# A change to a kernel

A Trainium2 kernel in Tile for eight cores. Each change is traced through the code before it is run; then its result is given, and at the end why.

## The inputs

From the reference program:

~~~python
kernel_name = 'mk_adaln_d1_jaxref_r4_0a29e5'
_drawn_inputs = setup_float32
def setup_float32(seed: int=0):
    np.random.seed(seed)
    _w = jnp.asarray
    def _L0_attn_setup():
        import jax, jax.numpy as jnp
        import numpy as np
        B, C, L = (64, 128, 1024)
        key = jax.random.key(0)
        x = jax.random.normal(key, (B, C, L), dtype=jnp.float32)
        return {'x': x}
    _L0_attn_in = _L0_attn_setup()
    def _L0_ffn_setup():
        import jax, jax.numpy as jnp
        import numpy as np
        D_MODEL = 1024
        D_FF = 2752
        key = jax.random.key(0)
        k1, k2, k3, k4 = jax.random.split(key, 4)
        x = jax.random.normal(k1, (2, 512, D_MODEL), dtype=jnp.float32)
        W_gate = jax.random.normal(k2, (D_FF, D_MODEL), dtype=jnp.float32) * D_MODEL ** (-0.5)
        W_up = jax.random.normal(k3, (D_FF, D_MODEL), dtype=jnp.float32) * D_MODEL ** (-0.5)
        W_down = jax.random.normal(k4, (D_MODEL, D_FF), dtype=jnp.float32) * D_FF ** (-0.5)
        return {'x': x, 'W_gate': W_gate, 'W_up': W_up, 'W_down': W_down}
    _L0_ffn_in = _L0_ffn_setup()
    _L0_c = _w((lambda *s: np.random.randn(*s).astype(np.float32) * 0.05)(2, 1024))
    _L0_wmod = _w((lambda *s: np.random.randn(*s).astype(np.float32) * 0.05)(1024, 6 * 1024) * 1024 ** (-0.5))
    _d = {'L0_attn_x': _L0_attn_in['x'], 'L0_ffn_W_gate': _L0_ffn_in['W_gate'], 'L0_ffn_W_up': _L0_ffn_in['W_up'], 'L0_ffn_W_down': _L0_ffn_in['W_down'], 'L0_c': _L0_c, 'L0_wmod': _L0_wmod}
    _x0 = _d['L0_attn_x']
    _d['L0_attn_x'] = jax.random.normal(jax.random.fold_in(jax.random.key(0), 1), (2, 2048, 1024), dtype=_x0.dtype)
    del _x0
    return _d
def setup_float32(seed=0):
    import zlib
    import numpy as np
    out = dict(_drawn_inputs(seed))
    spreads = {}
    factors = {}
    for name, (base, spread) in spreads.items():
        noise = np.random.default_rng([zlib.crc32(name.encode()), seed]).standard_normal(out[name].shape)
        drawn = base * np.exp(spread * noise) if base else spread * noise
        out[name] = jnp.asarray(drawn.astype(out[name].dtype))
    for name, factor in factors.items():
        out[name] = (out[name] * factor).astype(out[name].dtype)
    return out
def setup_inputs():
    return {k: jnp.asarray(v).astype(jnp.bfloat16) for k, v in setup_float32(0).items()}
~~~

## The kernel

This version passes the check below.

~~~python
import numpy as np
import concourse.bass as bass
import concourse.tile as tile
from concourse import mybir
from concourse.masks import make_identity
from concourse.replica_groups import get_cc_xor_peer_info
ALL = ("core_a", "core_b", "hbm")
BF = mybir.dt.bfloat16
F32 = mybir.dt.float32
ACTF = mybir.ActivationFunctionType
ALU = mybir.AluOpType
GROUPS = [list(range(8))]
NB = 8
NJ = 21
LEFT = 64
CHUNKS = [[0, 1, 2, 3, 4], [5, 6, 7, 8, 9], [10, 11, 12, 13, 14], [15, 16, 17, 18, 19, 20, 21]]
WDCH = [list(range(0, 11)), list(range(11, 22))]
def input_shard_spec():
    return {
        "L0_attn_x": (None, ALL, None),
        "L0_ffn_W_gate": (None, ALL),
        "L0_ffn_W_up": (None, ALL),
        "L0_ffn_W_down": (ALL, None),
    }
def kernel(tc, ins, outs):
    nc = tc.nc
    x_d = ins["L0_attn_x"]
    wg_d = ins["L0_ffn_W_gate"]
    wu_d = ins["L0_ffn_W_up"]
    wd_d = ins["L0_ffn_W_down"]
    c_d = ins["L0_c"]
    wm_d = ins["L0_wmod"]
    out = outs[0]
    sel_d = nc.inline_tensor(np.tile(np.eye(4, dtype=np.float32), (8, 1)), name="sel_tab")
    hl_d = nc.inline_tensor(np.kron(np.eye(8), np.tile(np.eye(2), (2, 1))).astype(np.float32), name="hl_tab")
    big = tc.tile_pool(name="big", bufs=1)
    per = tc.tile_pool(name="per", bufs=1)
    wrk = tc.tile_pool(name="wrk", bufs=3)
    with big as big, per as per, wrk as wrk, tc.tile_pool(name="drp", bufs=1, space=bass.MemoryType.DRAM) as drp:
        A0 = 0
        B0 = 45056
        C0 = B0 + 47104
        D0 = C0 + 22528
        E0 = D0 + 5120
        F0 = E0 + 8192
        H20 = F0 + 11008
        X10 = H20 + 8192
        XK0 = X10 + 8192
        def tl(pool, shape, dt, name, **k):
            return pool.tile(shape, dt, name=name, **k)
        ch_cols = [sum(256 if j < NJ else 128 for j in ch) for ch in CHUNKS]
        ch_off = [A0, A0 + 20480, B0, B0 + 20480]
        V, SC, GP, PE = nc.vector, nc.scalar, nc.gpsimd, nc.tensor
        SC.preload_act_table_set("natural_log_exp_and_others")
        c_sb = tl(per, [16, 128], BF, "c_sb")
        SC.dma_start(c_sb[:], c_d[:, :].rearrange("b (k p) -> (b k) p", p=128))
        sel = tl(per, [32, 4], F32, "sel")
        hl = tl(per, [32, 16], F32, "hl")
        selb = tl(per, [32, 4], BF, "selb")
        SC.dma_start(sel[:], sel_d[:, :])
        SC.dma_start(hl[:], hl_d[:, :])
        pid = nc.sync.partition_id()
        xs = tl(big, [128, 4, 1024], BF, "xs", offset=B0)
        for i in (0, 2, 1, 3):
            nc.sync.dma_start(xs[:, i, :], x_d[i // 2, (i % 2) * 128:(i % 2 + 1) * 128, :])
        wm = [tl(big, [128, 8, 384], BF, f"wm{h}", offset=B0 + 8192 + 6144 * h) for h in range(2)]
        def load_wm(h):
            for u in range(2):
                nc.sync.dma_start(
                    wm[h][:, 4 * u:4 * u + 4, :],
                    wm_d[512 * u:512 * (u + 1), bass.ds(pid * 384 + 3072 * h, 384)].rearrange("(k p) c -> p k c", p=128))
        NE = 10
        wgu_e = [tl(big, [128, NE * 128], BF, f"w_e{u}", offset=D0 + 2560 * u) for u in range(2)]
        LT = (NJ - NE) * 128 + 128
        wgu_l = [tl(big, [128, LT], BF, f"w_l{u}", offset=B0 + 20480 + 3072 * u) for u in range(2)]
        wd_sb = tl(big, [128, 2752], BF, "wd_sb", offset=B0 + 28672)
        def load_early(j0, j1):
            for w_sb, w_d in zip(wgu_e, (wg_d, wu_d)):
                v = w_d[0:NJ * 128, :].rearrange("(p j) d -> p j d", j=NJ)
                nc.sync.dma_start(w_sb[:, j0 * 128:j1 * 128].rearrange("p (j d) -> p j d", d=128), v[:, j0:j1, :])
        def load_late():
            for w_sb, w_d in zip(wgu_l, (wg_d, wu_d)):
                v = w_d[0:NJ * 128, :].rearrange("(p j) d -> p j d", j=NJ)
                nc.sync.dma_start(w_sb[:, 0:(NJ - NE) * 128].rearrange("p (j d) -> p j d", d=128), v[:, NE:NJ, :])
                nc.sync.dma_start(w_sb[0:LEFT, (NJ - NE) * 128:], w_d[NJ * 128:2752, :])
            nc.sync.dma_start(wd_sb[:], wd_d[:, :])
        load_wm(0)
        load_early(0, 5)
        load_wm(1)
        load_early(5, NE)
        ident = tl(per, [128, 128], BF, "ident")
        make_identity(nc, ident[:])
        oh = tl(per, [128, 32], BF, "oh")
        V.memset(oh[:], 0.0)
        V.memset(oh[:, 0:1], 1.0)
        ones = tl(per, [128, 128], BF, "ones")
        V.memset(ones[:], 1.0 / 1024.0)
        epst = tl(per, [128, 1], F32, "epst")
        V.memset(epst[:], 1e-5)
        stage = [tl(big, [128, ch_cols[i]], BF, f"stage{i}", offset=F0 + 2560 * i) for i in range(4)]
        stage_d = [tl(per, [128, 11, 128], BF, f"stage_d{i}") for i in range(2)]
        V.memset(stage_d[1][:, 10, :], 0.0)
        x1T = tl(big, [128, NB, 512], BF, "x1T", offset=X10)
        h2 = tl(big, [128, NB, 512], BF, "h2", offset=H20)
        strow = tl(big, [128, 2, 1280], BF, "strow", offset=B0 + 36864)
        K1 = tl(per, [128, 3, 8], F32, "K1")
        K2 = tl(per, [128, 3, 8], F32, "K2")
        K3 = tl(per, [128, 3, 8], F32, "K3")
        K4 = tl(per, [128, 3, 8], F32, "K4")
        GP.memset(K2[:, 2, :], 0.0)
        GP.memset(K3[:, 0, :], 0.0)
        def w_block(u, j):
            if j < NE:
                return wgu_e[u][:, j * 128:(j + 1) * 128]
            if j < NJ:
                return wgu_l[u][:, (j - NE) * 128:(j - NE + 1) * 128]
            return wgu_l[u][0:LEFT, (NJ - NE) * 128:]
        def chunk_groups(i, alloc, evac):
            blocks = []
            off = 0
            for j in CHUNKS[i]:
                for u in range(2):
                    n = 128 if j < NJ else LEFT
                    blocks.append((off, n, w_block(u, j), ident[0:n, 0:n]))
                    off += n
            def one(grp):
                pt = alloc([128, 1024], BF, "ptw")
                o0 = grp[0][0]
                for (o, m, src, idn) in grp:
                    PE.transpose(pt[:, o - o0:o - o0 + m], src, idn)
                e = grp[-1][0] + grp[-1][1]
                evac(stage[i][:, o0:e], pt[:, 0:e - o0])
            return [lambda g=blocks[n:n + 6]: one(g) for n in range(0, len(blocks), 6)]
        def wd_groups(i, alloc, evac):
            js = WDCH[i]
            def one(g):
                grp = js[g:g + 6]
                pt = alloc([128, 8, 128], BF, "ptd")
                for k, j in enumerate(grp):
                    if j < NJ:
                        src = wd_sb[:, 0:NJ * 128].rearrange("p (q j) -> p j q", j=NJ)[:, j, :]
                        PE.transpose(pt[:, k, :], src, ident[:])
                    else:
                        PE.transpose(pt[0:LEFT, k, :], wd_sb[:, NJ * 128:2752], ident[:])
                full = [j for j in grp if j < NJ]
                evac(stage_d[i][:, g:g + len(full), :], pt[:, 0:len(full), :])
                if len(full) < len(grp):
                    evac(stage_d[i][0:LEFT, g + len(full), :], pt[0:LEFT, len(full), :])
            return [lambda g=g: one(g) for g in range(0, 11, 6)]
        wgu = [None] * 4
        def send_chunk(i):
            wgu[i] = tl(big, [128, 8, ch_cols[i]], BF, f"wgu{i}", offset=ch_off[i])
            with tc.collective(replica_groups=GROUPS, shared_outs=[wgu[i][:]], sems=1, stream=f"w{i % 2}") as cc:
                inc = cc.remote_dma_broadcast_einops(wgu[i][:], stage[i][:], remote_sem=cc.sems[0], repeat="R p f -> S p R f")
                cc.wait_inc(cc.sems[0], inc, acquire=[wgu[i][:]])
        psA = tc.tile_pool(name="psA", bufs=1, space=bass.MemoryType.PSUM)
        ET = mybir.EngineType
        sched = tc.manual_schedule(engines={ET.PE, ET.DVE, ET.Activation})
        sched.__enter__()
        with psA as ps:
            def trt(shape, dt, name):
                return tl(ps, shape, dt, name, tag="tr", bufs=2)
            def rowt(name):
                return tl(ps, [128, 512], F32, name, tag="row", bufs=2)
            def xbt(name):
                return tl(ps, [128, 512], F32, name, tag="xb", bufs=4)
            z = tl(big, [128, 4, 1024], BF, "z", offset=B0 + 20480)
            mv = tl(per, [128, 4, 2], F32, "mv")
            rs = tl(per, [128, 4], F32, "rs")
            junk = tl(big, [128, 1024], BF, "junk", offset=C0 + 20480)
            nm = tl(per, [128, 2], F32, "nm")
            qaa = tl(big, [128, 2, 1024], BF, "qaa", offset=C0)
            qab = tl(big, [128, 2, 1024], BF, "qab", offset=C0 + 4096)
            qbb = tl(big, [128, 2, 1024], BF, "qbb", offset=C0 + 8192)
            st = [tl(per, [128, 2, 6], F32, f"st{i}") for i in range(4)]
            def bn(i, h):
                V.bn_stats(st[i][:, h, :], xs[:, i, 512 * h:512 * (h + 1)])
            def aggr(i):
                V.bn_aggr(mv[:, i, :], st[i][:].rearrange("p a b -> p (a b)"))
            def rstd(i, sc=1.0):
                SC.activation(rs[:, i:i + 1], mv[:, i, 1:2], ACTF.Ln, bias=epst[:], scale=sc)
                SC.activation(rs[:, i:i + 1], rs[:, i:i + 1], ACTF.Exp, scale=-0.5)
            def zap(i):
                V.tensor_scalar(z[:, i, :], xs[:, i, :], mv[:, i, 0:1], rs[:, i:i + 1], op0=ALU.subtract, op1=ALU.mult)
            sp = [xbt("sp0"), xbt("sp1"), xbt("sp2")]
            def tsum(g, t, src):
                w = 512 if g < 4 else 256
                for h in range(1024 // w):
                    c = 32 * (g if g < 4 else h)
                    dst = (sp[h] if g < 4 else sp[2])[c:c + 32, 0:w]
                    PE.matmul(dst, oh[:], src[:, t, w * h:w * (h + 1)], start=(t == 0), stop=(t == 1), tile_position=(0, c))
            cT = tl(per, [128, 16], F32, "cT")
            th = tl(per, [128, 16], F32, "th")
            scT = tl(per, [128, 2, 16], BF, "scT")
            ps_c = trt([128, 16], BF, "ps_c")
            PE.transpose(ps_c[:], c_sb[:], ident[0:16, 0:16])
            bn(0, 0)
            bn(0, 1)
            aggr(0)
            SC.activation(junk[:], xs[:, 2, :], ACTF.Copy, accum_out=nm[:, 0:1])
            rstd(0)
            SC.activation(th[:], ps_c[:], ACTF.Exp, scale=-1.0)
            bn(1, 0)
            V.tensor_scalar(nm[:, 1:2], nm[:, 0:1], -1.0 / 1024.0, None, op0=ALU.mult)
            V.tensor_scalar(mv[:, 2, 0:1], nm[:, 0:1], 1.0 / 1024.0, None, op0=ALU.mult)
            SC.activation(junk[:], xs[:, 2, :], ACTF.Square, bias=nm[:, 1:2], accum_out=mv[:, 2, 1:2])
            bn(1, 1)
            aggr(1)
            V.tensor_copy(cT[:], ps_c[:])
            GP.tensor_scalar(th[:], th[:], 1.0, None, op0=ALU.add)
            zap(0)
            V.reciprocal(th[:], th[:])
            GP.tensor_tensor(th[:], th[:], cT[:], op=ALU.mult)
            GP.tensor_copy(scT[:, 0, :], th[:])
            GP.tensor_tensor(scT[:, 1, :], th[:], scT[:, 0, :], op=ALU.subtract)
            rstd(2, 1.0 / 1024.0)
            rstd(1)
            bn(3, 0)
            zap(2)
            GP.tensor_tensor(qbb[:, 0, :], z[:, 2, :], z[:, 2, :], op=ALU.mult)
            bn(3, 1)
            aggr(3)
            zap(1)
            SC.activation(qaa[:, 0, :], z[:, 0, :], ACTF.Square)
            rstd(3)
            SC.activation(qaa[:, 1, :], z[:, 1, :], ACTF.Square)
            V.tensor_tensor(qab[:, 0, :], z[:, 0, :], z[:, 2, :], op=ALU.mult)
            zap(3)
            V.tensor_tensor(qab[:, 1, :], z[:, 1, :], z[:, 3, :], op=ALU.mult)
            SA, CA, GA = range(3)
            scv = scT[:].rearrange("p u (b k) -> p (u b) k", k=8)
            def mod_rows(h):
                pm = rowt(f"pm{h}")
                for k in range(8):
                    PE.matmul(pm[0:4, 0:384], scv[:, :, k], wm[h][:, k, :], start=(k == 0), stop=(k == 7))
                row = tl(per, [4, 384], F32, f"modrow{h}")
                SC.copy(row[:], pm[0:4, 0:384])
                G = tl(per, [32, 384], F32, f"modG{h}")
                with tc.collective(replica_groups=GROUPS, shared_outs=[G[:]], sems=1, stream=f"mod{h}") as cc:
                    inc = cc.remote_dma_broadcast_einops(G[:], row[:], remote_sem=cc.sems[0], repeat="R b f -> S (R b) f")
                    cc.wait_inc(cc.sems[0], inc, acquire=[G[:]])
                return G
            def mod_cols(h, G, alloc):
                pc = alloc(f"pc{h}")[:, 0:48].rearrange("p (j c) -> p j c", j=3)
                for j in range(3):
                    PE.matmul(pc[:, j, :], G[:, j * 128:(j + 1) * 128], hl[:], start=True, stop=True)
                m = tl(per, [128, 2, 3, 8], F32, f"mod{h}")
                for b in range(2):
                    V.tensor_copy(
                        m[:, b].rearrange("p c k -> p (c k)").rearrange("p (r j) -> p r j", j=3),
                        pc.rearrange("p j (r b) -> p b r j", b=2)[:, b])
                return m
            za, zb = z[:, 0:2, :], z[:, 2:4, :]
            warm = trt([128, 512], F32, "warm")
            for _ in range(24):
                PE.matmul(warm[:, 0:128], ident[:], ident[:], start=True, stop=True)
            tsum(3, 0, za)
            tsum(2, 0, zb)
            G0 = mod_rows(0)
            V.tensor_tensor(qbb[:, 1, :], z[:, 3, :], z[:, 3, :], op=ALU.mult)
            tsum(0, 0, qaa)
            tsum(3, 1, za)
            tsum(1, 0, qab)
            tsum(0, 1, qaa)
            tsum(2, 1, zb)
            tsum(1, 1, qab)
            tsum(4, 0, qbb)
            tsum(4, 1, qbb)
            for i, w in enumerate((512, 512, 256)):
                cs = slice(512 * i, 512 * i + w)
                SC.copy(strow[:, 0, cs], sp[i][:, 0:w])
                V.tensor_tensor(strow[:, 1, cs], sp[i][:, 0:w], strow[:, 0, cs], op=ALU.subtract)
            stG = tl(big, [32, 2, 1280], BF, "stG", offset=E0)
            with tc.collective(replica_groups=GROUPS, shared_outs=[stG[:]], sems=1, stream="stat") as cc:
                inc = cc.remote_dma_broadcast_einops(
                    stG[:].rearrange("p u f -> p (u f)"), strow[0:128:32].rearrange("p u f -> p (u f)"),
                    remote_sem=cc.sems[0], repeat="R q f -> S (R q) f")
                cc.wait_inc(cc.sems[0], inc, acquire=[stG[:]])
            for f in chunk_groups(0, trt, SC.copy):
                f()
            send_chunk(0)
            def clamp(eng, dst, src, shape):
                m = tl(wrk, shape, F32, "cl_m", tag="cl_m")
                s = tl(wrk, shape, F32, "cl_s", tag="cl_s")
                eng.scalar_tensor_tensor(m[:], src, -1.0, src, op0=ALU.mult, op1=ALU.max)
                eng.tensor_scalar(m[:], m[:], 0.25, None, op0=ALU.max)
                eng.tensor_scalar(s[:], src, 0.0, 2.0, op0=ALU.is_ge, op1=ALU.mult)
                eng.scalar_tensor_tensor(dst, s[:], -1.0, m[:], op0=ALU.add, op1=ALU.mult)
            NP = 4
            dg = tl(big, [128, 2, NB, 128], BF, "dg", offset=B0 + 8192)
            xb = [None] * NB
            def base_x(k):
                xb[k] = trt([128, 512], F32, f"xb{k}") if k in (2, 3) else xbt(f"xb{k}")
                for i in range(4):
                    PE.matmul(xb[k][:, i * 128:(i + 1) * 128], xs[:, i, k * 128:(k + 1) * 128], ident[:], start=(i == 0), stop=False,
                              skip_group_check=True)
            def base_g(k):
                for b in range(2):
                    PE.matmul(xb[k][:, 256 * b:256 * (b + 1)], dg[:, b, k, :], hT[:, k, 256 * b:256 * (b + 1)], start=False,
                              stop=(k >= 6), skip_group_check=True)
            V.tensor_copy(selb[:], sel[:])
            mod = mod_cols(0, G0, rowt)
            A1 = tl(per, [128, 2, 8], F32, "A1")
            V.tensor_scalar(A1[:], mod[:, :, CA, :], 1.0, None, op0=ALU.add)
            g1 = tl(per, [128, 2, 8], F32, "g1")
            gg = tl(per, [128, 2, 8], F32, "gg")
            clamp(V, g1[:], mod[:, :, GA, :], [128, 2, 8])
            V.tensor_scalar(gg[:], g1[:], 2.0, None, op0=ALU.mult)
            Aa, Ab, sa_, sb_ = A1[:, 0, :], A1[:, 1, :], mod[:, 0, SA, :], mod[:, 1, SA, :]
            GP.tensor_tensor(K1[:, 0, :], Aa, Aa, op=ALU.mult)
            GP.tensor_tensor(K1[:, 1, :], Aa, Ab, op=ALU.mult)
            GP.tensor_tensor(K1[:, 2, :], Ab, Ab, op=ALU.mult)
            GP.tensor_tensor(K2[:, 1, :], Aa, sb_, op=ALU.mult)
            GP.tensor_tensor(K3[:, 1, :], Ab, sa_, op=ALU.mult)
            hT = tl(big, [128, NB, 512], BF, "hT", offset=B0 + 28672)
            Dt = tl(big, [128, NB, 256], BF, "Dt", offset=C0 + 12288)
            def h_blocks(blk, eng, mid=None):
                pt = trt([128, 2, 512], BF, "ptz")
                for u in range(2):
                    for i in range(4):
                        PE.transpose(pt[:, u, i * 128:(i + 1) * 128], z[:, i, (blk + u) * 128:(blk + u + 1) * 128], ident[:])
                for u in range(2):
                    k = blk + u
                    for b in range(2):
                        hs = slice(256 * b, 256 * b + 256)
                        if eng is SC:
                            SC.activation(hT[:, k, hs], pt[:, u, hs], ACTF.Identity,
                                          bias=mod[:, b, SA, k:k + 1], scale=A1[:, b, k:k + 1])
                        else:
                            V.tensor_scalar(hT[:, k, hs], pt[:, u, hs], A1[:, b, k:k + 1], mod[:, b, SA, k:k + 1],
                                            op0=ALU.mult, op1=ALU.add)
                    if u == 0 and mid is not None:
                        mid()
            def dmake(k):
                V.tensor_tensor(Dt[:, k, :], hT[:, k, 256:512], hT[:, k, 0:256], op=ALU.subtract)
            def dgmake(eng, k):
                for b in range(2):
                    eng.tensor_scalar(dg[:, b, k, :], ident[:], gg[:, b, k:k + 1], None, op0=ALU.mult)
            V.scalar_tensor_tensor(K2[:, 0, :], Aa, 2.0, sa_, op0=ALU.mult, op1=ALU.mult)
            V.scalar_tensor_tensor(K3[:, 2, :], Ab, 2.0, sb_, op0=ALU.mult, op1=ALU.mult)
            V.scalar_tensor_tensor(K4[:, 0, :], sa_, 2048.0, sa_, op0=ALU.mult, op1=ALU.mult)
            V.scalar_tensor_tensor(K4[:, 1, :], sa_, 2048.0, sb_, op0=ALU.mult, op1=ALU.mult)
            V.scalar_tensor_tensor(K4[:, 2, :], sb_, 2048.0, sb_, op0=ALU.mult, op1=ALU.mult)
            h_blocks(6, SC)
            h_blocks(0, V)
            for k in (0, 1):
                base_x(k)
            for k in (0, 1):
                dgmake(GP, k)
            for k in (6, 7):
                GP.tensor_tensor(Dt[:, k, :], hT[:, k, 256:512], hT[:, k, 0:256], op=ALU.subtract)
            for k in (2, 3):
                dgmake(GP, k)
            ps_q = rowt("ps_q")[:, 0:40].rearrange("p (q k) -> p q k", k=8)
            E = tl(per, [128, 2, 2, 8], F32, "E")
            h_blocks(2, SC)
            for blk in range(NB):
                for u in range(2):
                    PE.matmul(ps_q[:, 0:4, blk], stG[:, u, blk * 128:(blk + 1) * 128], selb[:], start=(u == 0), stop=(u == 1))
            for v in range(2):
                for u in range(2):
                    PE.matmul(ps_q[:, 4, v:8:2], stG[:, u, 1024 + v * 128:1024 + (v + 1) * 128], selb[:], start=(u == 0), stop=(u == 1))
            T = tl(per, [128, 4, 3, 8], F32, "T")
            S3 = tl(per, [128, 3, 8], F32, "S3")
            M = tl(per, [128, 2, 8], F32, "M")
            kap = tl(per, [128, 2, 8], F32, "kap")
            QAA, QAB, ZA_, ZB_, QBB = 0, 1, 3, 2, 4
            for p, q in enumerate((QAA, QAB, QBB)):
                V.tensor_tensor(T[:, 0, p, :], ps_q[:, q, :], K1[:, p, :], op=ALU.mult)
            for t, (q, K) in enumerate(((ZA_, K2), (ZB_, K3))):
                V.tensor_tensor(T[:, 1 + t], K[:], ps_q[:, q:q + 1, :].to_broadcast([128, 3, 8]), op=ALU.mult)
            V.tensor_tensor(T[:, 0], T[:, 0], K4[:], op=ALU.add)
            V.tensor_tensor(T[:, 1], T[:, 1], T[:, 2], op=ALU.add)
            dgmake(V, 6)
            V.tensor_tensor(S3[:], T[:, 0], T[:, 1], op=ALU.add)
            dmake(0)
            V.tensor_tensor(M[:], S3[:, 0:2, :], S3[:, 1:3, :], op=ALU.max)
            dmake(1)
            V.tensor_tensor(E[:, 0], S3[:, 0:2, :], M[:], op=ALU.subtract)
            V.tensor_tensor(E[:, 1], S3[:, 1:3, :], M[:], op=ALU.subtract)
            h_blocks(4, SC, lambda: SC.activation(E[:], E[:], ACTF.Exp, scale=float(2048.0 ** -0.5)))
            base_g(0)
            base_g(1)
            base_x(6)
            base_g(6)
            G1 = mod_rows(1)
            base_x(7)
            dgmake(V, 7)
            base_g(7)
            dmake(2)
            V.tensor_tensor(M[:], E[:, 0], E[:, 1], op=ALU.add)
            V.reciprocal(M[:], M[:])
            dmake(3)
            V.tensor_tensor(M[:], M[:], g1[:], op=ALU.mult)
            dgmake(V, 4)
            V.tensor_tensor(kap[:, 0, :], E[:, 1, 0, :], M[:, 0, :], op=ALU.mult)
            V.scalar_tensor_tensor(kap[:, 1, :], E[:, 0, 1, :], -1.0, M[:, 1, :], op0=ALU.mult, op1=ALU.mult)
            dk = tl(big, [128, 2, 6, 128], BF, "dk", offset=C0)
            def kapmm(k):
                for b in range(2):
                    V.tensor_scalar(dk[:, b, k, :], ident[:], kap[:, b, k:k + 1], None, op0=ALU.mult)
                    PE.matmul(xb[k][:, 256 * b:256 * (b + 1)], dk[:, b, k, :], Dt[:, k, :], start=False, stop=True,
                              skip_group_check=True)
                SC.copy(x1T[:, k, :], xb[k][:])
            def stt(k):
                for b in range(2):
                    V.scalar_tensor_tensor(x1T[:, k, 256 * b:256 * (b + 1)], Dt[:, k, :], kap[:, b, k:k + 1],
                                           xb[k][:, 256 * b:256 * (b + 1)], op0=ALU.mult, op1=ALU.add)
            sqs = {k: tl(big, [128, 512], BF, f"sq{k}", offset=C0 + 4096 + 1024 * k) for k in range(8)}
            def square(eng, k):
                if eng is SC:
                    SC.activation(sqs[k][:], x1T[:, k, :], ACTF.Square)
                else:
                    eng.tensor_tensor(sqs[k][:], x1T[:, k, :], x1T[:, k, :], op=ALU.mult)
            ps_m = rowt("ps_m")
            ps_v = rowt("ps_v")
            sumn = [0, 0]
            def sums(w, k):
                PE.matmul((ps_m, ps_v)[w][:], ones[:], (x1T[:, k, :], sqs[k][:])[w], start=(sumn[w] == 0), stop=(sumn[w] == NB - 1))
                sumn[w] += 1
            kapmm(0)
            square(GP, 0)
            kapmm(1)
            square(GP, 1)
            for k in (2, 3):
                base_x(k)
                base_g(k)
            kapmm(2)
            square(GP, 2)
            kapmm(3)
            stt(6)
            square(SC, 6)
            dmake(4)
            dgmake(V, 5)
            sums(0, 0)
            sums(0, 1)
            base_x(4)
            base_g(4)
            base_x(5)
            base_g(5)
            dmake(5)
            kapmm(4)
            sums(0, 2)
            kapmm(5)
            stt(7)
            square(SC, 7)
            square(V, 3)
            square(V, 4)
            square(V, 5)
            for w, k in ((0, 3), (0, 6), (1, 0), (1, 6), (0, 4), (1, 1), (0, 5), (0, 7), (1, 3), (1, 2), (1, 4), (1, 7), (1, 5)):
                sums(w, k)
            load_late()
            mean = tl(big, [128, 512], BF, "mean", offset=C0 + 20480)
            msq = tl(big, [128, 512], F32, "msq", offset=C0)
            rst = tl(big, [128, 512], BF, "rst", offset=C0 + 21504)
            SC.activation(msq[:], ps_m[:], ACTF.Square)
            V.tensor_tensor(msq[:], ps_v[:], msq[:], op=ALU.subtract)
            V.tensor_copy(mean[:], ps_m[:])
            SC.activation(msq[:], msq[:], ACTF.Ln, bias=epst[:])
            SC.activation(rst[:], msq[:], ACTF.Exp, scale=-0.5)
            mod2 = mod_cols(1, G1, lambda n: trt([128, 512], F32, n))
            SB, CB, GB = range(3)
            A2 = tl(per, [128, 2, 8], F32, "A2")
            V.tensor_scalar(A2[:], mod2[:, :, CB, :], 1.0, None, op0=ALU.add)
            x1k = tl(big, [128, 4, 1024], BF, "x1k", offset=XK0)
            x1p = []
            for t in range(4):
                pt = tl(ps, [128, 1024], BF, f"ptx{t}", tag="xb", bufs=4)
                for blk in range(NB):
                    PE.transpose(pt[:, blk * 128:(blk + 1) * 128], x1T[:, blk, t * 128:(t + 1) * 128], ident[:])
                x1p.append(pt)
            idf = tl(per, [128, 128], F32, "idf")
            make_identity(nc, idf[:])
            g2 = tl(per, [128, 2, 8], F32, "g2")
            g2r = tl(per, [16, 128], F32, "g2r")
            gbd = drp.tile([2, 1024], F32, name="gbd")
            def xm(k):
                V.tensor_tensor(h2[:, k, :], x1T[:, k, :], mean[:], op=ALU.subtract)
            for k in range(3):
                xm(k)
            clamp(V, g2[:], mod2[:, :, GB, :], [128, 2, 8])
            pgt = trt([16, 128], F32, "pgt")
            PE.matmul(pgt[:], g2[:].rearrange("p b k -> p (b k)"), idf[:], start=True, stop=True)
            for k in range(NB):
                V.tensor_tensor(h2[:, k, :], h2[:, k, :], rst[:], op=ALU.mult)
                V.tensor_scalar(h2[:, k, 0:256], h2[:, k, 0:256], A2[:, 0, k:k + 1], mod2[:, 0, SB, k:k + 1], op0=ALU.mult, op1=ALU.add)
                SC.activation(h2[:, k, 256:512], h2[:, k, 256:512], ACTF.Identity, bias=mod2[:, 1, SB, k:k + 1], scale=A2[:, 1, k:k + 1])
                if k + 3 < NB:
                    xm(k + 3)
                if k in (2, 4):
                    SC.copy(x1k[:, k // 2 - 1, :], x1p[k // 2 - 1][:])
            for t in (2, 3):
                V.tensor_copy(x1k[:, t, :], x1p[t][:])
            V.tensor_copy(g2r[:], pgt[:])
            nc.sync.dma_start(gbd[:].rearrange("b (k p) -> (b k) p", p=128), g2r[:])
        psB = tc.tile_pool(name="psB", bufs=1, space=bass.MemoryType.PSUM, reuse_waits="tile")
        with psB as ps:
            def trb(shape, dt, name):
                return tl(ps, shape, dt, name, tag="tr", bufs=2)
            nmm = [0]
            first_tr = trb([128, 512], F32, "tr_first")
            first_m2 = tl(ps, [128, 512], F32, "m2_first", tag="m2", bufs=2)
            del first_tr, first_m2
            def mmt(name):
                n = nmm[0] % 6
                nmm[0] += 1
                if n < 4:
                    return tl(ps, [128, 512], F32, name, tag="m4", bufs=4)
                return tl(ps, [128, 512], F32, name, tag="m2", bufs=2)
            actv = tl(big, [128, 22, 512], BF, "actv", offset=C0)
            def wcol(j):
                for i, ch in enumerate(CHUNKS):
                    if j in ch:
                        return wgu[i], (j - ch[0]) * 256
            gb = tl(big, [128, 2, 1024], F32, "gb", offset=E0)
            for b in range(2):
                nc.sync.dma_start(gb[:, b, :], gbd[b:b + 1, :].to_broadcast([128, 1024]))
            c1, c2, c3 = (chunk_groups(i, trb, V.tensor_copy) for i in (1, 2, 3))
            d0, d1 = (wd_groups(i, trb, V.tensor_copy) for i in range(2))
            extra = {1: [*c1, lambda: send_chunk(1)], 3: [c2[0]], 4: [c2[1], lambda: send_chunk(2)],
                     5: [c3[0]], 6: [c3[1]], 7: [c3[2], lambda: send_chunk(3)],
                     8: [d0[0]], 9: [d0[1]], 10: [d1[0]], 11: [d1[1]]}
            first = 2
            groups = [list(range(first))] + [[j] for j in range(first, NJ)]
            for grp in groups:
                pg = {}
                for j in grp:
                    pg[j] = (mmt("pg"), mmt("pu"))
                for r in range(NB):
                    for j in grp:
                        wt, o = wcol(j)
                        PE.matmul(pg[j][0][:], wt[:, r, o:o + 128], h2[:, r, :], start=(r == 0), stop=(r == 7))
                        PE.matmul(pg[j][1][:], wt[:, r, o + 128:o + 256], h2[:, r, :], start=(r == 0), stop=(r == 7))
                for j in grp:
                    sg = tl(wrk, [128, 512], BF, "sg", tag="t512", bufs=5)
                    SC.activation(sg[:], pg[j][0][:], ACTF.Silu)
                    V.tensor_tensor(actv[:, j, :], pg[j][1][:], sg[:], op=ALU.mult)
                for f in extra.get(grp[-1], ()):
                    f()
            V.memset(actv[64:128, 21, :], 0.0)
            wt, o = wcol(21)
            pl = mmt("pl")
            for r in range(NB):
                PE.matmul(pl[:], wt[:, r, o:o + 128], h2[:, r, :], start=(r == 0), stop=(r == 7))
            sg = tl(wrk, [128, 512], BF, "sg", tag="t512", bufs=5)
            up = tl(wrk, [64, 512], BF, "up", tag="up", bufs=1)
            SC.activation(sg[0:64, :], pl[0:64, :], ACTF.Silu)
            SC.copy(up[:], pl[64:128, :])
            V.tensor_tensor(actv[0:64, 21, :], up[:], sg[0:64, :], op=ALU.mult)
            wd = [tl(big, [128, 8, 11, 128], BF, f"wd{i}", offset=A0 + 22528 * i) for i in range(2)]
            with tc.collective(replica_groups=GROUPS, shared_outs=[wd[0][:], wd[1][:]], sems=2, stream="wd") as cc:
                incs = []
                for i in range(2):
                    incs.append(cc.remote_dma_broadcast_einops(
                        wd[i][:].rearrange("p r a b -> p r (a b)"), stage_d[i][:].rearrange("p a b -> p (a b)"),
                        remote_sem=cc.sems[i], repeat="R p f -> S p R f"))
                for i in range(2):
                    cc.wait_inc(cc.sems[i], incs[i], acquire=[wd[i][:]])
            pieces = [(t, h * 512, 512) for t in range(4) for h in range(2)]
            pieces = pieces[:-1] + [(3, 512, 256), (3, 768, 128), (3, 896, 128)]
            obs = []
            off = 0
            for t, d0_, w in pieces:
                b = t // 2
                ds = slice(d0_, d0_ + w)
                po = mmt("po")
                for j in range(22):
                    PE.matmul(po[:, 0:w], actv[:, j, t * 128:(t + 1) * 128],
                              wd[j // 11][:, d0_ // 128:(d0_ + w) // 128, j % 11, :], start=(j == 0), stop=(j == 21))
                ob = tl(big, [128, w], BF, f"ob{len(obs)}", offset=F0 + off)
                off += 2 * w
                tmp = tl(wrk, [128, 512], BF, "tmp", tag="t512", bufs=5)
                V.tensor_tensor(tmp[:, 0:w], po[:, 0:w], gb[:, b, ds], op=ALU.mult)
                V.tensor_tensor(ob[:], tmp[:, 0:w], x1k[:, t, ds], op=ALU.add)
                obs.append(ob)
            sched.__exit__(None, None, None)
            rec_off = [B0 + 7168 * i for i in range(6)] + [H20, X10, X10 + 3584, X10 + 5376]
            recs = [tl(big, [128, 7, w], BF, f"rec{i}", offset=rec_off[i]) for i, (_, _, w) in enumerate(pieces)]
            with tc.collective(replica_groups=GROUPS, shared_outs=[q[:] for q in recs], sems=len(recs), stream="out") as cc:
                for arm in tc.SwitchCoreId(engines=[ET.Pool, ET.SP], n=128):
                    rank = arm.logical % 8
                    chip = arm.logical - rank
                    if rank:
                        peer = get_cc_xor_peer_info(arm.logical, rank)
                        for i, ob in enumerate(obs):
                            cc.remote_dma(recs[i][:, rank - 1, :], ob[:], remote_sem=cc.sems[i], pid=peer.peer_pid,
                                          routing_id=peer.peer_routing_id, dma_engine_mask=peer.peer_dma_mask)
                    else:
                        cc.wait_entry_barrier(synchronizes=[])
                        inc = sum(get_cc_xor_peer_info(chip + q, q).peer_dma_mask.bit_count() for q in range(1, 8))
                        for i, (t, d0_, w) in enumerate(pieces):
                            ov = out[t // 2].rearrange("(r t p) d -> t p r d", r=8, t=2)[t % 2][:, :, d0_:d0_ + w]
                            cc.wait_inc(cc.sems[i], inc, acquire=[recs[i][:]])
                            nc.sync.dma_start(ov[:, 0, :], obs[i][:])
                            nc.sync.dma_start(ov[:, 1:8, :], recs[i][:])
~~~

## The check

Each version is built for the chip and then run in the instruction-level simulator with its race detector on. The run must end, and the outputs must be finite and agree with the reference within bounds. A version can fail by a data race, a semaphore race, a deadlock, NaN or inf, wrong values, a read of memory that it has not written, or a refusal by the build. The simulator fills memory that was never written with NaN and refuses most reads of bytes that still belong to an earlier tile. Tile gives a tile its slot at its first write; tiles of one tag take their slots in the order in which the code first writes them, while other ready work may be reordered; a deadlock over slots is found when the kernel is built.

## Change 1, to the kernel above

~~~diff
--- before.py
+++ after.py
@@ -73,7 +73,7 @@
         wgu_e = [tl(big, [128, NE * 128], BF, f"w_e{u}", offset=D0 + 2560 * u) for u in range(2)]
         LT = (NJ - NE) * 128 + 128
         wgu_l = [tl(big, [128, LT], BF, f"w_l{u}", offset=B0 + 20480 + 3072 * u) for u in range(2)]
-        wd_sb = tl(big, [128, 2752], BF, "wd_sb", offset=B0 + 28672)
+        wd_sb = tl(big, [128, 2752], BF, "wd_sb", offset=C0 + 12288)
         def load_early(j0, j1):
             for w_sb, w_d in zip(wgu_e, (wg_d, wu_d)):
                 v = w_d[0:NJ * 128, :].rearrange("(p j) d -> p j d", j=NJ)
@@ -115,7 +115,7 @@
             if j < NJ:
                 return wgu_l[u][:, (j - NE) * 128:(j - NE + 1) * 128]
             return wgu_l[u][0:LEFT, (NJ - NE) * 128:]
-        def chunk_groups(i, alloc, evac):
+        def chunk_groups(i, alloc, evac, step=6):
             blocks = []
             off = 0
             for j in CHUNKS[i]:
@@ -130,7 +130,7 @@
                     PE.transpose(pt[:, o - o0:o - o0 + m], src, idn)
                 e = grp[-1][0] + grp[-1][1]
                 evac(stage[i][:, o0:e], pt[:, 0:e - o0])
-            return [lambda g=blocks[n:n + 6]: one(g) for n in range(0, len(blocks), 6)]
+            return [lambda g=blocks[n:n + 6]: one(g) for n in range(0, len(blocks), step)]
         def wd_groups(i, alloc, evac):
             js = WDCH[i]
             def one(g):
@@ -252,7 +252,7 @@
                 return m
             za, zb = z[:, 0:2, :], z[:, 2:4, :]
             warm = trt([128, 512], F32, "warm")
-            for _ in range(24):
+            for _ in range(44):
                 PE.matmul(warm[:, 0:128], ident[:], ident[:], start=True, stop=True)
             tsum(3, 0, za)
             tsum(2, 0, zb)
@@ -276,7 +276,8 @@
                     stG[:].rearrange("p u f -> p (u f)"), strow[0:128:32].rearrange("p u f -> p (u f)"),
                     remote_sem=cc.sems[0], repeat="R q f -> S (R q) f")
                 cc.wait_inc(cc.sems[0], inc, acquire=[stG[:]])
-            for f in chunk_groups(0, trt, SC.copy):
+            spare = [lambda sh, dt, nm: tl(ps, sh, dt, nm, tag="xb", bufs=4), lambda sh, dt, nm: tl(ps, sh, dt, nm, tag="row", bufs=2)]
+            for f in chunk_groups(0, lambda *q: spare.pop(0)(*q), SC.copy, 8):
                 f()
             send_chunk(0)
             def clamp(eng, dst, src, shape):
@@ -290,7 +291,7 @@
             dg = tl(big, [128, 2, NB, 128], BF, "dg", offset=B0 + 8192)
             xb = [None] * NB
             def base_x(k):
-                xb[k] = trt([128, 512], F32, f"xb{k}") if k in (2, 3) else xbt(f"xb{k}")
+                xb[k] = trt([128, 512], F32, f"xb{k}") if k in (2, 3) else (rowt if k in (4, 5) else xbt)(f"xb{k}")
                 for i in range(4):
                     PE.matmul(xb[k][:, i * 128:(i + 1) * 128], xs[:, i, k * 128:(k + 1) * 128], ident[:], start=(i == 0), stop=False,
                               skip_group_check=True)
@@ -299,6 +300,15 @@
                     PE.matmul(xb[k][:, 256 * b:256 * (b + 1)], dg[:, b, k, :], hT[:, k, 256 * b:256 * (b + 1)], start=False,
                               stop=(k >= 6), skip_group_check=True)
             V.tensor_copy(selb[:], sel[:])
+            ptz = {}
+            def z_tr(blk):
+                pt = trt([128, 2, 512], BF, "ptz")
+                for u in range(2):
+                    for i in range(4):
+                        PE.transpose(pt[:, u, i * 128:(i + 1) * 128], z[:, i, (blk + u) * 128:(blk + u + 1) * 128], ident[:])
+                ptz[blk] = pt
+            z_tr(6)
+            z_tr(0)
             mod = mod_cols(0, G0, rowt)
             A1 = tl(per, [128, 2, 8], F32, "A1")
             V.tensor_scalar(A1[:], mod[:, :, CA, :], 1.0, None, op0=ALU.add)
@@ -315,10 +325,9 @@
             hT = tl(big, [128, NB, 512], BF, "hT", offset=B0 + 28672)
             Dt = tl(big, [128, NB, 256], BF, "Dt", offset=C0 + 12288)
             def h_blocks(blk, eng, mid=None):
-                pt = trt([128, 2, 512], BF, "ptz")
-                for u in range(2):
-                    for i in range(4):
-                        PE.transpose(pt[:, u, i * 128:(i + 1) * 128], z[:, i, (blk + u) * 128:(blk + u + 1) * 128], ident[:])
+                if blk not in ptz:
+                    z_tr(blk)
+                pt = ptz[blk]
                 for u in range(2):
                     k = blk + u
                     for b in range(2):
@@ -343,8 +352,11 @@
             V.scalar_tensor_tensor(K4[:, 2, :], sb_, 2048.0, sb_, op0=ALU.mult, op1=ALU.mult)
             h_blocks(6, SC)
             h_blocks(0, V)
+            G1 = mod_rows(1)
             for k in (0, 1):
                 base_x(k)
+            for k in (6, 4, 5, 7):
+                dgmake(V, k)
             for k in (0, 1):
                 dgmake(GP, k)
             for k in (6, 7):
@@ -371,7 +383,6 @@
                 V.tensor_tensor(T[:, 1 + t], K[:], ps_q[:, q:q + 1, :].to_broadcast([128, 3, 8]), op=ALU.mult)
             V.tensor_tensor(T[:, 0], T[:, 0], K4[:], op=ALU.add)
             V.tensor_tensor(T[:, 1], T[:, 1], T[:, 2], op=ALU.add)
-            dgmake(V, 6)
             V.tensor_tensor(S3[:], T[:, 0], T[:, 1], op=ALU.add)
             dmake(0)
             V.tensor_tensor(M[:], S3[:, 0:2, :], S3[:, 1:3, :], op=ALU.max)
@@ -379,20 +390,16 @@
             V.tensor_tensor(E[:, 0], S3[:, 0:2, :], M[:], op=ALU.subtract)
             V.tensor_tensor(E[:, 1], S3[:, 1:3, :], M[:], op=ALU.subtract)
             h_blocks(4, SC, lambda: SC.activation(E[:], E[:], ACTF.Exp, scale=float(2048.0 ** -0.5)))
-            base_g(0)
-            base_g(1)
-            base_x(6)
-            base_g(6)
-            G1 = mod_rows(1)
-            base_x(7)
-            dgmake(V, 7)
-            base_g(7)
+            for k in (0, 1):
+                base_g(k)
+            for k in (6, 7, 4, 5, 2, 3):
+                base_x(k)
+                base_g(k)
             dmake(2)
             V.tensor_tensor(M[:], E[:, 0], E[:, 1], op=ALU.add)
             V.reciprocal(M[:], M[:])
             dmake(3)
             V.tensor_tensor(M[:], M[:], g1[:], op=ALU.mult)
-            dgmake(V, 4)
             V.tensor_tensor(kap[:, 0, :], E[:, 1, 0, :], M[:, 0, :], op=ALU.mult)
             V.scalar_tensor_tensor(kap[:, 1, :], E[:, 0, 1, :], -1.0, M[:, 1, :], op0=ALU.mult, op1=ALU.mult)
             dk = tl(big, [128, 2, 6, 128], BF, "dk", offset=C0)
@@ -412,8 +419,8 @@
                     SC.activation(sqs[k][:], x1T[:, k, :], ACTF.Square)
                 else:
                     eng.tensor_tensor(sqs[k][:], x1T[:, k, :], x1T[:, k, :], op=ALU.mult)
-            ps_m = rowt("ps_m")
-            ps_v = rowt("ps_v")
+            ps_m = xbt("ps_m")
+            ps_v = xbt("ps_v")
             sumn = [0, 0]
             def sums(w, k):
                 PE.matmul((ps_m, ps_v)[w][:], ones[:], (x1T[:, k, :], sqs[k][:])[w], start=(sumn[w] == 0), stop=(sumn[w] == NB - 1))
@@ -422,37 +429,27 @@
             square(GP, 0)
             kapmm(1)
             square(GP, 1)
-            for k in (2, 3):
-                base_x(k)
-                base_g(k)
             kapmm(2)
             square(GP, 2)
             kapmm(3)
             stt(6)
+            dmake(4)
+            kapmm(4)
             square(SC, 6)
-            dmake(4)
-            dgmake(V, 5)
             sums(0, 0)
-            sums(0, 1)
-            base_x(4)
-            base_g(4)
-            base_x(5)
-            base_g(5)
             dmake(5)
-            kapmm(4)
-            sums(0, 2)
             kapmm(5)
             stt(7)
+            square(SC, 4)
             square(SC, 7)
             square(V, 3)
-            square(V, 4)
             square(V, 5)
-            for w, k in ((0, 3), (0, 6), (1, 0), (1, 6), (0, 4), (1, 1), (0, 5), (0, 7), (1, 3), (1, 2), (1, 4), (1, 7), (1, 5)):
+            for w, k in ((0, 1), (0, 2), (1, 0), (0, 3), (0, 6), (0, 4), (1, 6), (0, 5), (1, 1), (0, 7), (1, 4), (1, 3), (1, 2), (1, 5), (1, 7)):
                 sums(w, k)
             load_late()
-            mean = tl(big, [128, 512], BF, "mean", offset=C0 + 20480)
+            mean = tl(big, [128, 512], BF, "mean", offset=C0 + 18432)
             msq = tl(big, [128, 512], F32, "msq", offset=C0)
-            rst = tl(big, [128, 512], BF, "rst", offset=C0 + 21504)
+            rst = tl(big, [128, 512], BF, "rst", offset=C0 + 19456)
             SC.activation(msq[:], ps_m[:], ACTF.Square)
             V.tensor_tensor(msq[:], ps_v[:], msq[:], op=ALU.subtract)
             V.tensor_copy(mean[:], ps_m[:])
@@ -478,9 +475,6 @@
                 V.tensor_tensor(h2[:, k, :], x1T[:, k, :], mean[:], op=ALU.subtract)
             for k in range(3):
                 xm(k)
-            clamp(V, g2[:], mod2[:, :, GB, :], [128, 2, 8])
-            pgt = trt([16, 128], F32, "pgt")
-            PE.matmul(pgt[:], g2[:].rearrange("p b k -> p (b k)"), idf[:], start=True, stop=True)
             for k in range(NB):
                 V.tensor_tensor(h2[:, k, :], h2[:, k, :], rst[:], op=ALU.mult)
                 V.tensor_scalar(h2[:, k, 0:256], h2[:, k, 0:256], A2[:, 0, k:k + 1], mod2[:, 0, SB, k:k + 1], op0=ALU.mult, op1=ALU.add)
@@ -491,8 +485,6 @@
                     SC.copy(x1k[:, k // 2 - 1, :], x1p[k // 2 - 1][:])
             for t in (2, 3):
                 V.tensor_copy(x1k[:, t, :], x1p[t][:])
-            V.tensor_copy(g2r[:], pgt[:])
-            nc.sync.dma_start(gbd[:].rearrange("b (k p) -> (b k) p", p=128), g2r[:])
         psB = tc.tile_pool(name="psB", bufs=1, space=bass.MemoryType.PSUM, reuse_waits="tile")
         with psB as ps:
             def trb(shape, dt, name):
@@ -513,13 +505,19 @@
                     if j in ch:
                         return wgu[i], (j - ch[0]) * 256
             gb = tl(big, [128, 2, 1024], F32, "gb", offset=E0)
-            for b in range(2):
-                nc.sync.dma_start(gb[:, b, :], gbd[b:b + 1, :].to_broadcast([128, 1024]))
+            def gate_rows():
+                pgt = trb([16, 128], F32, "pgt")
+                PE.matmul(pgt[:], g2[:].rearrange("p b k -> p (b k)"), idf[:], start=True, stop=True)
+                V.tensor_copy(g2r[:], pgt[:])
+                nc.sync.dma_start(gbd[:].rearrange("b (k p) -> (b k) p", p=128), g2r[:])
+                for b in range(2):
+                    nc.sync.dma_start(gb[:, b, :], gbd[b:b + 1, :].to_broadcast([128, 1024]))
             c1, c2, c3 = (chunk_groups(i, trb, V.tensor_copy) for i in (1, 2, 3))
             d0, d1 = (wd_groups(i, trb, V.tensor_copy) for i in range(2))
             extra = {1: [*c1, lambda: send_chunk(1)], 3: [c2[0]], 4: [c2[1], lambda: send_chunk(2)],
                      5: [c3[0]], 6: [c3[1]], 7: [c3[2], lambda: send_chunk(3)],
-                     8: [d0[0]], 9: [d0[1]], 10: [d1[0]], 11: [d1[1]]}
+                     8: [d0[0]], 9: [d0[1]], 10: [d1[0]], 11: [d1[1]],
+                     12: [lambda: clamp(V, g2[:], mod2[:, :, GB, :], [128, 2, 8])], 13: [gate_rows]}
             first = 2
             groups = [list(range(first))] + [[j] for j in range(first, NJ)]
             for grp in groups:
@@ -557,7 +555,7 @@
                 for i in range(2):
                     cc.wait_inc(cc.sems[i], incs[i], acquire=[wd[i][:]])
             pieces = [(t, h * 512, 512) for t in range(4) for h in range(2)]
-            pieces = pieces[:-1] + [(3, 512, 256), (3, 768, 128), (3, 896, 128)]
+            pieces = pieces[:-1] + [(3, 512, 256), (3, 768, 256)]
             obs = []
             off = 0
             for t, d0_, w in pieces:
@@ -574,7 +572,7 @@
                 V.tensor_tensor(ob[:], tmp[:, 0:w], x1k[:, t, ds], op=ALU.add)
                 obs.append(ob)
             sched.__exit__(None, None, None)
-            rec_off = [B0 + 7168 * i for i in range(6)] + [H20, X10, X10 + 3584, X10 + 5376]
+            rec_off = [B0 + 7168 * i for i in range(6)] + [H20, X10, X10 + 3584]
             recs = [tl(big, [128, 7, w], BF, f"rec{i}", offset=rec_off[i]) for i, (_, _, w) in enumerate(pieces)]
             with tc.collective(replica_groups=GROUPS, shared_outs=[q[:] for q in recs], sems=len(recs), stream="out") as cc:
                 for arm in tc.SwitchCoreId(engines=[ET.Pool, ET.SP], n=128):
~~~

### Trace

1. Hunks, in order.
 - `wd_sb` moves to `C0+12288`.
 - `chunk_groups` gains `step=6`, used only in the `range`.
 - The warm-up loop runs 44 trips on tag `tr`.
 - Chunk 0 takes its PSUM from `spare` (one `xb`, one `row`) with step 8.
 - `xb4` and `xb5` move to tag `row`.
 - `z_tr(6)` and `z_tr(0)` are hoisted, and `h_blocks` reads `ptz`.
 - `mod_rows(1)` and the `dgmake` calls for 6, 4, 5, 7 come earlier.
 - The `base_x`/`base_g` calls are regrouped.
 - `ps_m` and `ps_v` move to tag `xb`.
 - The order of squares and sums changes.
 - `mean` and `rst` move to `C0+18432` and `C0+19456`.
 - The gate clamp, `pgt` and `gb` work move into extras 12 and 13.
 - The output has 9 pieces and 9 `rec_off` entries.

2. Chunk 0 by hand. `CHUNKS[0]` is j = 0..4, with two blocks of 128 columns each, so `blocks` has 10 entries at offsets 0, 128, ..., 1152, and `stage[0]` is [128, 1280]. The return line is `[lambda g=blocks[n:n + 6]: one(g) for n in range(0, len(blocks), step)]`. With step 8, n takes 0 and 8.
 - At n=0 the slice is blocks 0..5, and `evac(stage[i][:, o0:e], ...)` writes columns 0..767.
 - At n=8 the slice is `blocks[8:14]`, which is blocks 8 and 9, and columns 1024..1279 are written.
 - Blocks 6 and 7 (j=3, gate and up) are in no group.

 Does the default of six fill the gap elsewhere? Only the stride became `step`; the slice length stayed 6.

3. Does anything else write columns 768..1023 of `stage[0]`? The tile sits at `F0`, bytes F0+1536..F0+2047 per partition for that gap. The only `stage` writer is `evac` in `one`. `stage_d[1]` has a memset; `stage[0]` has none. The `ob` tiles share F0 but come after all expert work. Printed offsets put no earlier tile there: `gb` and `stG` end at or before F0. The bytes are therefore never written.

4. Who reads them? `send_chunk(0)` runs directly afterwards and passes `stage[i][:]`, all 1280 columns, to `remote_dma_broadcast_einops`. The DMA thus reads 256 unwritten columns on every partition. The result lands in `wgu[0]`, and for j=3 `wcol` gives offset 768, so `wt[:, r, 768:1024]` feeds both matmuls. The unwritten bytes would reach `actv[:, 3, :]` and every output. No schedule avoids this.

5. `spare.pop(0)` is called once per group. Two groups and two entries match, and the shape [128, 1024] bf16 is 2048 bytes, one bank. Nothing runs out there.

6. Tag `row`, two slots, in first-write order: `pm0`, `ptw`, `pc0`, `pm1`, `ps_q`, `xb4`, `xb5`. `pc0` follows the `SC.copy` of `pm0`. `pm1` follows the stage copy of `ptw`. `ps_q` follows the `mod` copies. `xb4` follows the `modrow1` copy, and `xb5` follows the T multiplies. Each release precedes its taker without needing a later PE instruction.

7. Tag `xb`, four slots: `sp0`, `sp1`, `sp2`, `ptw`, `xb0`, `xb1`, `xb6`, `xb7`, `ps_m`, `ps_v`, then `ptx0..3`. `sums(0, 0)` comes after `kapmm(0)`, whose `SC.copy` frees `xb0`; `ps_v` follows the same for `xb1`. `ptx0` and `ptx1` follow `stt(6)` and `stt(7)`. The last two follow the `ps_m` and `ps_v` reads. No cycle.

8. Tag `tr`: `ps_c`, `warm`, `ptz6`, `ptz0`, `ptz2`, `ptz4`, `xb2`, `xb3`, `pc1`. `h_blocks(6, SC)` and `h_blocks(0, V)` read the hoisted tiles before `ptz2` and `ptz4` are written. `xb3` needs `h_blocks(4)`, whose Exp needs E from Vector work placed earlier; that work needs `ps_q`, written earlier still. It closes.

9. The `dg` diagonals: GpSimd makes 0..3, Vector makes 6, 4, 5, 7 after `gg`, all ahead of the `base_g` loop. The dropped `dgmake` calls are thus all replaced. GpSimd reads `ident` in SBUF, so the Trainium skill's ban on PSUM for that engine is respected.

10. Sums: w=0 covers 0, 1, 2, 3, 6, 4, 5, 7 and w=1 covers 0, 6, 1, 4, 3, 2, 5, 7. Each has eight, so `stop` falls on the last. Squares exist for all eight k: GpSimd 0, 1, 2; Scalar 6, 4, 7; Vector 3, 5.

11. `wd_sb` spans C0+12288..C0+17792, over `Dt` (dead after `stt(7)`) and under `actv`, where 1024 bytes per j make it j=12..17. Reads of `wd_sb` end at extra 11, and `actv[:, 12]` is written only after that, so the bytes themselves do not conflict in code order. If `actv` as a whole must await the release of `wd_sb` at its first write (j=0), Vector would wait for PE transposes behind j=11, whose PSUM needs Vector: a cycle. Whether an offset tile waits as a whole or by bytes is not decided by a printed line, so this stays open as a possible deadlock.

12. `mean` ends at C0+19456 and `rst` at C0+20480, clear of `wd_sb` (17792) and of `sq7` (ending at C0+12288).

13. Extras 12 and 13: the clamp writes `g2` before `gate_rows` reads it; `idf` and `mod2` are written earlier; `pgt` is a `tr` tile after the last `ptd`. `gb` is filled before the first `po` multiply reads it, since that read is traced later.

14. Pieces: 9 widths, 9 offsets. The two 256-wide records take 7·256·2 = 3584 bytes each, X10..X10+7168, within 8192. The `ob` total stays 8192 bytes.

15. Weighing. The skipped blocks 6 and 7 are certain, and the broadcast of `stage[0]` reads 256 columns that nothing wrote; NaN in the outputs would be the consequence rather than the first event. The whole-tile wait in step 11 rests on an undecided point and ranks second. The forecast is a failure at the read of never-written `stage[0]` bytes.

Verdict before the run: it reads memory that it has not written, or goes out of bounds (chance of passing: 3 in 100).

### Result

The version deadlocked.

~~~text
concourse.bass_interp.DeadlockException: Deadlock detected!
Tile wd0_1309 (needed by I-1312, InstRemoteDMABroadcastHostgenTriggerAnt from kernel.py::549) is waiting for a slot of tag 'offset=0 bytes=22528 bufs=1 align_bytes=32' of pool 'big' (bufs=1); live tiles on the bytes of that tag's free slots: wgu0_336, wgu1_802.
Tile wd1_1310 (needed by I-1312, InstRemoteDMABroadcastHostgenTriggerAnt from kernel.py::549) is waiting for a slot of tag 'offset=22528 bytes=22528 bufs=1 align_bytes=32' of pool 'big' (bufs=1); live tiles on the bytes of that tag's free slots: wgu1_802.
Tile actv_744 (needed by I-784, InstTensorTensor from kernel.py::535) is waiting for a slot of tag 'offset=92160 bytes=22528 bufs=1 align_bytes=32' of pool 'big' (bufs=1); live tiles on the bytes of that tag's free slots: wd_sb_126.
Tile ptw_850 (needed by I-851, InstMatmult from kernel.py::130) is waiting for a slot of tag 'tr' of pool 'psB' (bufs=2); all of that tag's slots are held by ptw_788, ptw_796.
If the tiles on a line above must be live at the same time, raise bufs= for their tag or give some of them another tag.
If tiles on the same bytes must be live at the same time, give one of them other bytes, for example with offset= or a larger ring window.
Core 0, ins I-787, InstTensorTensor from kernel.py::535 deadlocked waiting for instruction I-784, InstTensorTensor from kernel.py::535 to start in instruction I-787
Core 0, ins I-795, InstTensorCopy from kernel.py::132 deadlocked waiting for instruction I-787, InstTensorTensor from kernel.py::535 to start in instruction I-795
Core 0, ins I-801, InstTensorCopy from kernel.py::132 deadlocked waiting for instruction I-795, InstTensorCopy from kernel.py::132 to start in instruction I-801
Core 0, ins I-806, InstRemoteDMABroadcastHostgenTriggerAnt from kernel.py::154 deadlocked waiting for instruction I-801, InstTensorCopy from kernel.py::132 to complete in instruction I-806
[cut]
~~~

## Trying a fix

Step 11's open case: actv_744 (offset=92160, C0) waits at I-784 for wd_sb_126, whose last reads follow at extra 11; I-787, I-795, I-801 queue behind. E0 is idle between `stG` and extra 13's `gb`. Steps 2-4's unwritten `stage[0]` columns need slice length `step`.

~~~diff
--- before.py
+++ after.py
@@ -74,5 +74,5 @@
         LT = (NJ - NE) * 128 + 128
         wgu_l = [tl(big, [128, LT], BF, f"w_l{u}", offset=B0 + 20480 + 3072 * u) for u in range(2)]
-        wd_sb = tl(big, [128, 2752], BF, "wd_sb", offset=C0 + 12288)
+        wd_sb = tl(big, [128, 2752], BF, "wd_sb", offset=E0)
         def load_early(j0, j1):
             for w_sb, w_d in zip(wgu_e, (wg_d, wu_d)):
@@ -131,5 +131,5 @@
                 e = grp[-1][0] + grp[-1][1]
                 evac(stage[i][:, o0:e], pt[:, 0:e - o0])
-            return [lambda g=blocks[n:n + 6]: one(g) for n in range(0, len(blocks), step)]
+            return [lambda g=blocks[n:n + step]: one(g) for n in range(0, len(blocks), step)]
         def wd_groups(i, alloc, evac):
             js = WDCH[i]
~~~

`wd_sb` takes 5504 of E0's 8192 bytes, after the `ps_q` matmuls release `stG` and before `gb` is first written, so `actv` waits for none of its reads and `wgu3` stays clear of it too. Groups of 8 and 2 blocks cover all 1280 stage columns within one [128, 1024] bf16 bank, from two `spare` entries. The remaining risk is a third fault in the reordered PSUM tags or the late gate work; the counts by hand show none. Chance of passing: 84 in 100.

The patched version passed the check.

The run confirms that both edits together build, finish and match; neither hunk was run alone, so the `step` slice rests on the code, and nothing was run on a chip. The patch cures the deadlock and keeps the change's aim; it gives up only the place at `C0 + 12288`. The old `B0 + 28672` would also break the cycle, but `wgu[3]` would again wait for `wd_sb`.

## Why change 1 failed

The deciding rule is in the check: a tile takes its slot at its first write. The slot is the whole tile's, so `actv` at j=0 waits for any live tile under its 22 rows, although that row shares no byte with `wd_sb`. Before the change `wd_sb` lay under `wgu[3]`, which also waited for extra 11, but whose first reader is j=15.

On a chip. The build stops while the instructions are being ordered, so no program exists and nothing reaches a chip.

The trace in hindsight. Step 11 found the right tiles and the right cycle, then left it open: "Whether an offset tile waits as a whole or by bytes is not decided by a printed line". The check states that a slot comes at the tile's first write, and `actv` is declared as one tile, `tl(big, [128, 22, 512], BF, "actv", offset=C0)`.

Step 15 then ranked the cycle second. A deadlock over slots is found at build, before any read of memory, so it comes first whenever it exists.

Steps 2 to 4 hold by the code: the skipped blocks 6 and 7 leave 256 columns unwritten. No run showed this fault, since the build stopped earlier. The patched version does not have it: it slices `blocks[n:n + step]`.

To carry over. When a tile is moved onto bytes of another offset tile, take whichever of the two is written first in the code, compare its last use with the other tile's first write of any part, not of the overlapping rows, and follow the in-order queues between the two. A slot deadlock at build outranks a fault met in simulation.
